# Expert phase reworked: high half transposed by DMA, low half on the PE in fp16, 71 tiles with a static head and remainder

A Trainium2 kernel in raw Bass, reviewed for correctness before it was run.

## The reference

~~~python
import numpy as np
import jax
import jax.numpy as jnp
def _softmax(x, axis=-1):
    return jax.nn.softmax(x, axis=axis)
def _gelu(x):
    return jax.nn.gelu(x, approximate=True)
def _silu(x):
    return jax.nn.silu(x)
def _sigmoid(x):
    return jax.nn.sigmoid(x)
def _layernorm(x, axis=-1, eps=1e-05):
    m = jnp.mean(x, axis=axis, keepdims=True)
    v = jnp.var(x, axis=axis, keepdims=True)
    return (x - m) / jnp.sqrt(v + eps)
def _scatter_add(tgt, idx, src, axis=0):
    return tgt.at[idx].add(src)
def _segment_sum(src, seg, n):
    return jax.ops.segment_sum(src, seg, n)
kernel_name = 'mk_xattn_ffn_d1_seqx_r2_444e0b'
def setup_inputs(seed: int=0):
    np.random.seed(seed)
    _w = jnp.asarray
    def _rec_inputs():
        import jax
        import jax.numpy as jnp
        _rk = jax.random.key(seed)
        x = -0.0003929 + 0.9999 * jax.random.normal(jax.random.fold_in(_rk, 1), (4, 2048, 512), jnp.float32)
        _lenS = 2048 - jax.random.randint(jax.random.fold_in(_rk, 7), (4,), 0, max(1, 2048 // 4) + 1, jnp.int32)
        _lenS2 = 77 - jax.random.randint(jax.random.fold_in(_rk, 8), (4,), 0, max(1, 77 // 4) + 1, jnp.int32)
        _ctx_512P = jax.random.normal(jax.random.fold_in(_rk, 11), (4, 16, 256), jnp.float32)
        _ctx_512c = jax.random.dirichlet(jax.random.fold_in(_rk, 511), 0.3 * jnp.ones((16,), jnp.float32), (4, 77))
        _ctx_512t = jnp.einsum('bsk,bkd->bsd', _ctx_512c, _ctx_512P)
        _ctx_512t = _ctx_512t * jax.lax.rsqrt(jnp.mean(jnp.square(_ctx_512t)) + 1e-12) * 0.953939
        ctx_512 = -1.39393e-06 + 0.999914 * (_ctx_512t + 0.3 * jax.random.normal(jax.random.fold_in(_rk, 611), (4, 77, 256), jnp.float32))
        return (x, ctx_512)
    x, ctx_512 = _rec_inputs()
    def _L0_xattn_setup():
        import jax, jax.numpy as jnp
        import numpy as np
        HEADS = 16
        D_MODEL = 512
        IMG_MODEL = 256
        D_K = D_MODEL // HEADS
        key = jax.random.key(seed)
        ks = jax.random.split(key, 12)
        B, LQ, LKV = (8, 1024, 512)
        s_dm = 1.0 / np.sqrt(D_MODEL)
        s_im = 1.0 / np.sqrt(IMG_MODEL)
        return {'q': jax.random.normal(ks[0], (B, LQ, D_MODEL), jnp.float32), 'k': jax.random.normal(ks[1], (B, LKV, IMG_MODEL), jnp.float32), 'v': jax.random.normal(ks[2], (B, LKV, IMG_MODEL), jnp.float32), 'Wq': jax.random.normal(ks[3], (D_MODEL, D_MODEL), jnp.float32) * s_dm, 'bq': jnp.zeros((D_MODEL,), jnp.float32), 'Wk': jax.random.normal(ks[4], (IMG_MODEL, D_MODEL), jnp.float32) * s_im, 'bk': jnp.zeros((D_MODEL,), jnp.float32), 'Wv': jax.random.normal(ks[5], (IMG_MODEL, D_MODEL), jnp.float32) * s_im, 'bv': jnp.zeros((D_MODEL,), jnp.float32), 'Wo': jax.random.normal(ks[6], (D_MODEL, D_MODEL), jnp.float32) * s_dm, 'bo': jnp.zeros((D_MODEL,), jnp.float32)}
    _L0_xattn_all = _L0_xattn_setup()
    _L0_xattn_in = {k: v for k, v in _L0_xattn_all.items() if k in ('Wq', 'bq', 'Wk', 'bk', 'Wv', 'bv', 'Wo', 'bo')}
    del _L0_xattn_all
    def _L0_ffn_setup():
        import jax, jax.numpy as jnp
        import numpy as np
        B, S, H, E = (2, 4096, 512, 8)
        SCALE = 0.5
        key = jax.random.key(seed)
        k1, k2 = jax.random.split(key)
        x = jax.random.normal(k1, (B, S, H), dtype=jnp.float32)
        gate_w = jax.random.normal(k2, (E, H), dtype=jnp.float32) * 0.02
        coeff = SCALE * (1.0 + 0.05 * jnp.arange(E, dtype=jnp.float32))
        expert_w = coeff[:, None, None] * jnp.eye(H, dtype=jnp.float32)
        return {'x': x, 'gate_w': gate_w, 'expert_w': expert_w}
    _L0_ffn_all = _L0_ffn_setup()
    _L0_ffn_in = {k: v for k, v in _L0_ffn_all.items() if k in ('gate_w', 'expert_w')}
    del _L0_ffn_all
    return {'x': x, 'ctx_512': ctx_512, 'L0_xattn_Wq': _L0_xattn_in['Wq'], 'L0_xattn_bq': _L0_xattn_in['bq'], 'L0_xattn_Wk': _L0_xattn_in['Wk'], 'L0_xattn_bk': _L0_xattn_in['bk'], 'L0_xattn_Wv': _L0_xattn_in['Wv'], 'L0_xattn_bv': _L0_xattn_in['bv'], 'L0_xattn_Wo': _L0_xattn_in['Wo'], 'L0_xattn_bo': _L0_xattn_in['bo'], 'L0_ffn_gate_w': _L0_ffn_in['gate_w'], 'L0_ffn_expert_w': _L0_ffn_in['expert_w']}
def reference(x, ctx_512, L0_xattn_Wq, L0_xattn_bq, L0_xattn_Wk, L0_xattn_bk, L0_xattn_Wv, L0_xattn_bv, L0_xattn_Wo, L0_xattn_bo, L0_ffn_gate_w, L0_ffn_expert_w):
    import jax
    import jax.numpy as jnp
    def _L0_xattn_ref(q, k, v, Wq, bq, Wk, bk, Wv, bv, Wo, bo):
        import jax, jax.numpy as jnp
        import numpy as np
        HEADS = 16
        D_MODEL = 512
        IMG_MODEL = 256
        D_K = D_MODEL // HEADS
        B, LQ, _ = q.shape
        LKV = k.shape[1]
        qh = (q @ Wq + bq).reshape(B, LQ, HEADS, D_K).transpose(0, 2, 1, 3)
        kh = (k @ Wk + bk).reshape(B, LKV, HEADS, D_K).transpose(0, 2, 1, 3)
        vh = (v @ Wv + bv).reshape(B, LKV, HEADS, D_K).transpose(0, 2, 1, 3)
        scale = 1.0 / np.sqrt(D_K)
        scores = jnp.einsum('bhqd,bhkd->bhqk', qh, kh) * scale
        attn = jax.nn.softmax(scores, axis=-1)
        out = jnp.einsum('bhqk,bhkd->bhqd', attn, vh)
        concat = out.transpose(0, 2, 1, 3).reshape(B, LQ, D_MODEL)
        return concat @ Wo + bo
    def _L0_ffn_ref(x, gate_w, expert_w):
        import jax, jax.numpy as jnp
        import numpy as np
        B, S, H, E = (2, 4096, 512, 8)
        SCALE = 0.5
        scores = jnp.einsum('bsh,eh->bse', x, gate_w)
        chosen = jnp.argmax(scores, axis=-1)
        onehot = jax.nn.one_hot(chosen, gate_w.shape[0], dtype=x.dtype)
        expert_out = jnp.einsum('bsh,efh->bsef', x, expert_w)
        return x + jnp.einsum('bsef,bse->bsf', expert_out, onehot)
    x = x + _L0_xattn_ref(_layernorm(x, axis=-1), ctx_512, ctx_512, L0_xattn_Wq, L0_xattn_bq, L0_xattn_Wk, L0_xattn_bk, L0_xattn_Wv, L0_xattn_bv, L0_xattn_Wo, L0_xattn_bo)
    x = x + _L0_ffn_ref(_layernorm(x, axis=-1), L0_ffn_gate_w, L0_ffn_expert_w)
    return x
_drawn_inputs = setup_inputs
def setup_inputs(seed=0):
    import zlib
    import numpy as np
    out = dict(_drawn_inputs(seed))
    spreads = {'L0_xattn_bq': (0.0, 0.389),
     'L0_xattn_bk': (0.0, 0.8),
     'L0_xattn_bv': (0.0, 0.1),
     'L0_xattn_bo': (0.0, 0.1)}
    factors = {'L0_ffn_gate_w': 2.778}
    for name, (base, spread) in spreads.items():
        noise = np.random.default_rng([zlib.crc32(name.encode()), seed]).standard_normal(out[name].shape)
        drawn = base * np.exp(spread * noise) if base else spread * noise
        out[name] = jnp.asarray(drawn.astype(out[name].dtype))
    for name, factor in factors.items():
        out[name] = (out[name] * factor).astype(out[name].dtype)
    return out
~~~

## The kernel before

This version passed the check below.

Parts that the change does not touch are left out, as marked.

~~~python
import math
from contextlib import ExitStack
import concourse.bass as bass
from concourse import mybir
F32, F32R, F16, BF16, I32 = (mybir.dt.float32, mybir.dt.float32r, mybir.dt.float16,
                             mybir.dt.bfloat16, mybir.dt.int32)
ALU = mybir.AluOpType
ACT = mybir.ActivationFunctionType
X = mybir.AxisListType.X
P = 128
B, LQ, DM = 4, 2048, 512
LK, DC = 77, 256
H = 16
DK = DM // H
E = 8
EPS = 1e-5
KT = DM // P
CT = DC // P
HG = P // DK
TPC = 4
CH = TPC * P
NCHUNK = B * LQ // CH
CPB = NCHUNK // B
P_DVE = 2
KR = 3 * DK + 1
VR = 96
VC = DK + 1
NTOK = B * LQ
REGION = NTOK + P
ROW = DM + 3
C_RSTD, C_NMR, C_ID = DM, DM + 1, DM + 2
NTILE = NTOK // P + E
UNROLL = 8
SCALE = 1.0 / float(DK) ** 0.5
TOP = 16384.0
TOP_QK = 2048.0
ROW_ONE = 16384.0
def order(text):
    names = [(w.rstrip("0123456789"), w) for w in text.split()]
    return [(kind, *(int(d) for d in w[len(kind):])) for kind, w in names]
STEPS = order("""
    T0 T1 NM C0 T2 C1 T3 O0 C2 S00 S01 Q0 S02 S03 O1 S10 M00 C3 S11 M01 Q1 S12 PV0 S13 M02 GC M03 M10 S20 S21 M11 M12
    O2 M13 S22 S23 Q2 R S30 S31 PV1 M20 Q3 S32 M21 S33 M22 PV2 M23 O3 M30 GX PV3 M31 M32 M33
""")
VECTOR = order("""
    T0 T1 NM C0 T2 C1 K T3 O0 B0 P00 P01 C2 Q0 O1 M00 B1 L0 C3 M01 L1 P10 P11 L2 Q1 M02 GC M03 L3 M10 M11 H P20 LE P21
    M12 V00 V01 O2 M13 B2 Q2 R V10 V11 M20 SL P30 Q3 V20 M21 M22 M23 V21 P31 O3 M30 B3 GX VE V30 M31 M32 M33 V31
""")
SCALAR = order("""
    T0 T1 C0 T2 C1 T3 S00 S01 C2 Q0 S02 S03 C3 S10 S11 Q1 S12 S13 EX0 S20 S21 S22 S23 Q2 X0 S30 S31 Q3 S32 X1 X2 S33 X3
""")
GPSIMD = order("""
    A0 A1 A2 P02 P03 A3 P12 P13 F P22 P23 P32 P33 G D
""")
STEPS_FIRST = order("""
    CX0 CX1 K0 K1 K2 K3 T0 AT T1 T2 AB CG DV0 T3 DV1 Q0 BT M00 M01 Q1 M02 DV2 M03 M10 M11 BB Q2 Q3 M12 M13 M20 DV3 M21
    M22 M23 M30 M31 M32 M33
""")
VECTOR_FIRST = order("""
    VC0 Z KZ VC1 CM CB ST0 ST1 GM ST2 ST3 MQ0 BQ SA MQ1 MQ2 MQ3 OM0 MK MA L0 AR OM1 L1 AS T0 T1 L2 GT T2 WQ0 T3 OM2
    OM3 L3 BM WQ1 Q0 M00 KL BR LE WQ2 M01 Q1 M02 M03 WQ3 BS M10 GS M11 DV0 Q2 DV1 Q3 M12 M13 M20 M21 M22 M23 M30 M31
    M32 M33
""")
SCALAR_FIRST = order("""
    PZ0 CA KE0 KE1 KE2 KE3 XN0 XN1 XN2 T0 T1 T2 XN3 WQ0 T3 KH BV WQ1 Q0 WQ2 PZ1 WQ3 Q1 X0 DV0 Q2 DV1 Q3 EX0 X1 DV2 X2
    EX1 WO0 X3
""")
GPSIMD_FIRST = order("""
    LN VO KC F KD
""")
STEPS_ZERO = order("""
    GY NM DW0 T0 T1 T2 T3 S00 S01 DW1 DW2 S02 DW3 S03 Q0 S10 S11 M00 PV0 M01 S12 M02 Q1 S13 S20 DT M03 S21 M10 PV1 S22
    M11 M12 S23 Q2 M13 DG S30 S31 Q3 M20 M21 DB S32 M22 S33 M23 PV2 M30 DK M31 GX M32 M33 PV3
""")
VECTOR_ZERO = order("""
    GY NM DV2 DW0 DV3 T0 T1 WO0 T2 T3 P00 P01 DW1 DW2 CV L0 DW3 Q0 WO1 M00 P10 L1 V00 M01 M02 Q1 P11 V01 L2 P20 DT M03
# ... lines 77 to 79 left out
SCALAR_ZERO = order("""
# ... lines 81 to 83 left out
GPSIMD_ZERO = order("""
    P02 P03 P12 P13 P22 F P23 P32 P33 TR A0 A1 A2 A3
""")
STEPS_LAST = order("""
# ... lines 88 to 90 left out
VECTOR_LAST = order("""
# ... lines 92 to 94 left out
SCALAR_LAST = order("""
# ... lines 96 to 98 left out
STEPS_END = order("""
    C0 C1 C2 C3 E30 O0 E31 GC E32 O1 R E33 O2 E40 E41 O3 E42 E43 E50 E51 E52 E53 E60 E61 E62 E63 E70 E71 E72 E73
""")
VECTOR_END = order("""
    C0 C1 C2 C3 E30 O0 B0 E31 GC H E32 O1 B1 R PD SL E33 TA O2 B2 E40 E41 O3 B3 VE TB E42 E43 E50 E51 E52 E53
    E60 E61 E62 E63 E70 E71 E72 E73
""")
SCALAR_END = order("""
    C0 C1 C2 C3 E30 E31 E32 E33 E40 E41 E42 E43 E50 E51 E52 E53 E60 E61 E62 E63 E70 E71 E72 E73
""")
FRONT, CORE, TAIL = {"T", "Q", "M", "GX"}, {"NM", "S", "PV", "P", "V", "K", "A"}, {"C", "O", "GC", "R", "B", "H", "VE", "SL", "G", "D"}
NEXT = {"X", "L", "LE", "F"}
SUMS = {"EX"}
BANKED = {"T", "C", "NM", "Q", "M", "O", "GX", "GC", "R", "E", "DW", "DT", "DG", "DB", "DK", "GY"}
SPLIT = {"T", "C", "Q", "E", "DG"}
WB, SB = 4, 2
def steps_of(front, core, tail, new=False, table=STEPS, sums=False):
    return [s for s in table if (s[0] in FRONT and front) or (s[0] in CORE and core) or (s[0] in TAIL and tail)
            or (s[0] in NEXT and new) or (s[0] in SUMS and sums)]
assert VECTOR.index(("GC",)) < VECTOR.index(("GX",))
assert STEPS[-1] == ("M", KT - 1, TPC - 1)
for _pe, _dve, _act in ((STEPS, VECTOR, SCALAR), (STEPS_FIRST, VECTOR_FIRST, SCALAR_FIRST),
                        (STEPS_ZERO, VECTOR_ZERO, SCALAR_ZERO), (STEPS_LAST, VECTOR_LAST, SCALAR_LAST), (STEPS_END, VECTOR_END, SCALAR_END)):
    for _kinds, _table in ((BANKED, _dve), (SPLIT, _act)):
        assert [s for s in _pe if s[0] in _kinds] == [s for s in _table if s[0] in _kinds]
STARTS = {id(STEPS): (STEPS_FIRST, STEPS_ZERO), id(VECTOR): (VECTOR_FIRST, VECTOR_ZERO),
          id(SCALAR): (SCALAR_FIRST, SCALAR_ZERO), id(GPSIMD): (GPSIMD_FIRST, GPSIMD_ZERO)}
ENDINGS = {id(STEPS): (STEPS_LAST, STEPS_END), id(VECTOR): (VECTOR_LAST, VECTOR_END),
           id(SCALAR): (SCALAR_LAST, SCALAR_END)}
class Chunk:
# ... lines 129 to 133 left out
    def static(self):
        return isinstance(self.b, int)
    @property
    def n(self):
# ... lines 138 to 144 left out
    def is_(self, k):
        return self.static and self.n == k
    @property
    def before_loop(self):
        return self.static and self.n <= 0
    def steps(self, table=STEPS):
        i = self.n if self.static else 1
        if i >= NCHUNK - 1 and id(table) in ENDINGS:
            return ENDINGS[id(table)][i - NCHUNK + 1]
        if i < 1:
            return STARTS[id(table)][i + 1]
        return steps_of(i < NCHUNK - 1, i < NCHUNK, True, i < NCHUNK - 2, table, not self.static)
    def number(self, what, kinds):
        own = [s for s in self.steps() if s[0] in kinds]
        first, second, full = (len([s for s in t if s[0] in kinds])
                               for t in (STEPS_FIRST, STEPS_ZERO, steps_of(True, True, True)))
        k = own.index(what)
        if self.is_(-1):
            return k
        if self.is_(0):
            return first + k
        if self.is_(NCHUNK):
            before = len([s for s in STEPS_LAST if s[0] in kinds])
            return first + second + full * (NCHUNK - 2) + before + k
        return (self.n - 1) * full + (first + second + k)
def build(nc, x, ctx, Wq, bq, Wk, bk, Wv, bv, Wo, bo, gate_w, expert_w, out):
    es = ExitStack()
    sems = {}
    def sb(name, shape, dt=F32, stack=es):
        return stack.enter_context(nc.sbuf_tensor(name, shape, dt))
    def sem(name):
        if name not in sems:
            sems[name] = es.enter_context(nc.semaphore(name))
        return sems[name]
    def wait_alone(eng, name, value):
        eng.wait_ge(sem(name), value)
        eng.sem_inc(sem("waited_alone"))
    def steps(eng, name):
        n = [0]
        def do(ins):
            n[0] += 1
            ins.then_inc(sem(name), 1)
            eng.wait_ge(sem(name), n[0])
        return do
    rows = nc.dram_tensor("rows_by_expert", [E * REGION + 2 * P, ROW], F32)
    rows = rows.ap()
    out_rows = out.rearrange("b s d -> (b s) d")
    ident = sb("ident", [P, P])
    base = sb("base", [P, E])
    inv = sb("inv", [P, 8])
    scl = sb("scl", [P, 8])
    S_K, S_WQ, S_V, S_WO, S_G, S_WG, S_E = range(7)
    er_pre = sb("er_pre", [P, KT, DM])
    mx_e = sb("mx_e", [P, 1])
    mx_1 = sb("mx_1", [1, 1])
    mx_2 = sb("mx_2", [1, 1], BF16)
    e_sum = sb("e_sum", [P, 2 * E])
    pows = sb("pows", [P, 2, TPC])
    pay = sb("pay", [P, 2, TPC, ROW])
    mv2 = sb("mv2", [P, TPC, 2])
    ve2 = sb("ve2", [P, TPC])
    slot = sb("slot", [P, 2, TPC], I32)
    attention = ExitStack()
    def sa(name, shape, dt=F32):
        return sb(name, shape, dt, attention)
    wo = [sa(f"wo_{s}", [P, KT, DM], F16) for s in ("hi", "lo")]
    gt = [sa(f"gate_{s}", [P, KT, E], F16) for s in ("hi", "lo")]
    wg = [sa(f"wogate_{s}", [P, KT, E], F16) for s in ("hi", "lo")]
    k_nat = [sa(f"k_nat_{s}", [P, KT, B + 1, LK], F16) for s in ("hi", "lo")]
    k_next = sa("k_next", [P, H, LK], F16)
    k_now = sa("k_now", [P, H, LK], F16)
    k_cur = sa("k_cur", [P, KT, HG * LK], F16)
    v_now = [sa(f"v_now_{s}", [VR, H, VC], F16) for s in ("hi", "lo")]
    v_all = [sa(f"v_all_{s}", [VR, B, H, VC], F16) for s in ("hi", "lo")]
    tri = sa("tri", [P, P], BF16)
    ones = sa("ones", [P, P], BF16)
    bo_rep = sa("bo_rep", [P, DM])
    bq_s = sa("bq_s", [P, KT])
    gate_c = sa("gate_c", [P, E])
    exp_scale = sa("exp_scale", [P, 1])
    inv_y = sa("inv_y", [P, 1])
    inv_gc = sa("inv_gc", [P, 1])
    weight8 = sa("weight8", [P, E])
    token = sa("token", [P, TPC])
    bst = sa("bst", [P, TPC, 6])
    mv = sa("mv", [P, TPC, 2])
    ve = sa("ve", [P, TPC])
    rstd = sa("rstd", [P, TPC])
    std = sa("std", [P, 2, TPC])
    nmr = sa("nmr", [P, TPC])
    negmax = sa("negmax", [P, TPC, H])
# ... lines 236 to 242 left out
    low = -(-nc.sbuf_base // 64) * 64
    place = {"q_st": 0, "spare": 16384, "pp": 32768, "pf": 49152, "cc": 57344, "cT": 65536, "nmT": 73728, "xt3": 75776,
             "experts": 83968, "end": 149504}
    assert low + place["end"] <= nc.sbuf_usable_end
    SLOT = 2 * KT * DM * 2
    def at(name, shape, dt, where, more=0):
# ... lines 249 to 251 left out
    xt = [slot_at(f"xt_{c}", [P, TPC, DM], F32, k) for c, k in ((0, 1), (1, 2), (2, 0))]
    xt.append(at("xt_3", [P, TPC, DM], F32, "xt3"))
    xn = slot_at("xn", [P, TPC, DM], F32, 3)
    xnT = [slot_at(f"xnT_{s}", [P, KT, CH], F16, 4, n * SLOT // 2) for n, s in enumerate(("hi", "lo"))]
    q = [slot_at(f"q_{s}", [P, KT, CH], F16, 5 + n) for n, s in enumerate(("hi", "lo"))]
    wq = [slot_at(f"wq_{s}", [P, KT, DM], F16, 7, n * SLOT // 2) for n, s in enumerate(("hi", "lo"))]
    er = [slot_at(f"er_{e}", [P, KT, DM], F32, e + 1) for e in range(E - 1)] + [er_pre]
    e_w = slot_at("e_w", [P, E, 2, KT, DM], F16, 0)
    xv = x.rearrange("b (c t p) d -> (b c) p t d", t=TPC, p=P)
    def row_factors(m, pool, do):
        par = m.slot % 2
        wait_alone(pool, "ln2_stats", m.n + 1)
        do(nc.gpsimd.tensor_tensor(pay[:, par, :, C_RSTD], ve2[:], pows[:, 0, :], ALU.pow))
        do(nc.gpsimd.tensor_tensor(mv2[:, :, 1], mv2[:, :, 0], pay[:, par, :, C_RSTD], ALU.mult))
        nc.gpsimd.tensor_scalar(pay[:, par, :, C_NMR], mv2[:, :, 1], -1.0, None, ALU.mult)\
            .then_inc(sem("pay_stats"), 1)
    def scatter(m, pool):
# ... lines 269 to 271 left out
        for t in range(TPC):
            nc.gpsimd.indirect_dma_start(
                out=rows, out_offset=bass.IndirectOffsetOnAxis(ap=slot[:, par, t:t + 1], axis=0),
                in_=pay[:, par, t, :], in_offset=None).then_inc(sem(f"scattered{par}"), 16)
    def load_keys(eng, b, dst, name, parts=range(3)):
        for part in parts:
            half = part // 2
            for j in range(HG):
                src = k_nat[half][j * DK:(j + 1) * DK, :, bass.ds(b, 1), :].rearrange("p g a s -> p (g a) s")
                eng.dma_start(dst[part * DK:(part + 1) * DK, j:H:HG, :], src).then_inc(sem(name), 16)
    def build_k(tt, b):
        for j in range(HG):
# ... lines 284 to 289 left out
    def copy_v(b):
        for dst, src in zip(v_now, v_all):
            ins = nc.vector.tensor_copy(dst[:], src[:, bass.ds(b, 1), :, :].rearrange("p a h k -> p (a h) k"))
        ins.then_inc(sem("v_built"), 1)
    row = at("row", [P, UNROLL, ROW], F32, "cc")
    tab = at("tab", [P, 2, NTILE], I32, "q_st", 16384 - 576)
    def load_rows(sp, t, u):
        first = sp.value_load(tab[0:1, 0, bass.ds(t, 1)], min_val=0, max_val=E * REGION)
        sp.dma_start(row[:, u, :], rows[bass.ds(first, P), :]).then_inc(sem(f"row_in{u}"), 16)
    with ExitStack() as st:
        q_st = at("q_st", [P, H, CH], F16, "q_st")
        nmT = at("nmT", [H, CH], F16, "nmT")
        pf = at("pf", [LK, HG, CH], F32, "pf")
        pp = [at(f"p_{s}", [VR, 2, HG, CH], F16, "pp", n * 8192) for n, s in enumerate(("hi", "lo"))]
        cc = at("cc", [P, TPC, DM], F32, "cc")
        cT = [at(f"cT_{s}", [P, KT, CH], F16, "cT", n * 4096) for n, s in enumerate(("hi", "lo"))]
        used_up = [0]
        def late(name, shape, dt=F32):
            size = 4 * math.prod(shape[1:])
            used_up[0] += -(-size // 32) * 32
            assert used_up[0] <= 16384 - 576
            return at(name, shape, dt, "q_st", used_up[0] - -(-size // 32) * 32)
        zrow = late("zrow", [P, ROW])
# ... lines 313 to 317 left out
        jump = late("jump", [P, E])
        tile = late("tile", [P, NTILE])
        start = late("start", [P, NTILE])
        which = late("which", [P, NTILE])
        ge = late("ge", [P, NTILE, E])
        moved = late("moved", [P, NTILE, E])
        padf = late("padf", [P, E])
        pads = late("pads", [P, E], I32)
        sbank = [st.enter_context(nc.psum_tensor(f"scoresT{c}", [P, 512], F32)) for c in range(SB)]
        obank = [st.enter_context(nc.psum_tensor(f"pv{c}", [P, 512], F32)) for c in range(2)]
        wbank = [st.enter_context(nc.psum_tensor(f"work{c}", [P, 512], F32)) for c in range(WB)]
        blk = st.enter_context(nc.Block())
        def spare(name, shape, dt, where):
            return at(name, shape, dt, "spare", where)
        raw_q = at("raw_q", [P, KT, DM], F32, "cc")
        raw_o = at("raw_o", [P, KT, DM], F32, "xt3")
        woT = at("woT", [P, KT, DM], F32, "cT")
        cx = at("cx", [LK, B, DC], F32, "pf")
        raw_k = at("raw_k", [P, CT, DM], F32, "pf", 4096)
        kf = at("kf", [P, KT, B, LK], F32, "q_st")
        raw_v = spare("raw_v", [P, CT, DM], F32, 0)
# ... lines 339 to 347 left out
        BQ, BK, BO, BV = range(4)
# ... lines 349 to 367 left out
        def piece(p):
            return pieces[bass.ds(2 * p, 2), :, :].rearrange("a p h -> p a h")
        full = steps_of(True, True, True)
        assert len([st_ for st_ in full if st_[0] in BANKED]) % WB == 0
        def use(i, *what):
            return i.number(what, BANKED)
        def bank_of(i, *what):
            j = i if i.static else Chunk(0, 1)
            return wbank[j.number(what, BANKED) % WB]
        def iterations(eng, iteration):
            iteration(Chunk(0, -1))
            iteration(Chunk(0, 0))
            with eng.Fori(0, B - 1) as b:
                for c in range(CPB):
                    iteration(Chunk(b, c + 1))
            for c in range(CPB):
                iteration(Chunk(B - 1, c + 1))
        def has_ln(i):
            return not i.static or i.n + 2 < NCHUNK
        class OwnCount:
            def __init__(self, per):
                self.per, self.before, self.done, self.base = per, 0, 0, 0
            def begin(self, i):
                if not i.static:
                    if i.c == 1:
                        self.before += self.done
                    else:
                        assert self.done == self.per, self.done
                    self.base = (i.n - 1) * self.per + self.before
                else:
# ... lines 398 to 400 left out
            def value(self):
                return self.base + self.done
        def p_lo(tt, eng, i, g, j):
            wait_alone(eng, "exp_done", H * i.n + g * HG + j + 1 + SB)
            return tt.tensor_tensor(pp[1][0:LK, g % 2, j, :], pf[:, j, :], pp[0][0:LK, g % 2, j, :], ALU.subtract)
        @blk.sync
        def _(sp):
            def load(dst, src, name):
                sp.dma_start(dst, src).then_inc(sem(name), 16)
            def prologue():
# ... lines 411 to 419 left out
                load(bo_rep[:], bo.rearrange("(a n) -> a n", a=1).to_broadcast([P, DM]), "ld_bo_rep")
                with nc.allow_non_contiguous_dma(reason="two bias vectors by feature"):
                    load(bvec[:, BV, :], bv.rearrange("(t p) -> p t", p=P), "ld_bias")
                    load(bvec[:, BO, :], bo.rearrange("(t p) -> p t", p=P), "ld_bias")
# ... lines 424 to 427 left out
            def stack_queries(i, g):
                if i.is_(-1) and g >= 2:
                    return
                if g % 2 and not i.is_(-1):
                    wait_alone(sp, "scores_ready", H * i.n + (g + 1) * HG)
                if g % 2 or i.static:
# ... lines 434 to 447 left out
            def iteration(i):
                if not i.is_(-1) and not i.is_(NCHUNK):
                    sp.wait_ge(sem("work_used"), use(i, "NM") + 1)
                    sp.dma_start(q_st[3 * DK:KR, :, :], nmT[:])\
# ... lines 452 to 487 left out
        def _(pool):
# ... lines 489 to 508 left out
            def prologue():
# ... lines 510 to 517 left out
                do(nc.gpsimd.memset(k_now[:], ROW_ONE))
                pool.nop().then_inc(sem("k_now_clear"), 1)
            def value_ones():
                pool.wait_ge(sem("v_zero"), 2)
                nc.gpsimd.memset(v_all[0][:, :, :, DK], 1.0).then_inc(sem("v_clear"), 1)
            def rank_tables():
# ... lines 524 to 533 left out
                nc.gpsimd.iota(token[:], pattern=[[P, TPC]], base=0, channel_multiplier=1,
                               allow_small_or_imprecise_dtypes=True).then_inc(sem("tables_ready"), 1)
            def first_stacks():
                pool.wait_ge(sem("k_now_clear"), 1)
# ... lines 538 to 585 left out
            do(nc.gpsimd.memset(zrow[:, C_ID:C_ID + 1].bitcast(I32), 1 << 20))
            pool.nop().then_inc(sem("e_consts"), 1)
            nc.gpsimd.dma_start(rows[E * REGION:E * REGION + P, :], zrow[:]).then_inc(sem("padded"), 16)
            pool.wait_ge(sem("pads_ready"), 1)
# ... lines 590 to 600 left out
        def _(pe):
            HL = ((0, 0), (1, 0), (0, 1))
# ... lines 603 to 635 left out
            def scale_step(kind):
                if kind == "AT":
                    pe.wait_ge(sem("ma_ready"), 2)
                    nc.tensor.transpose(scale_bank[0:2, 0:P], ma[:], ident[:]).then_inc(sem("a_turned"), 1)
                if kind == "AB":
                    pe.wait_ge(sem("ones_ready"), 1)
# ... lines 642 to 644 left out
                if kind == "BT":
                    pe.wait_ge(sem("mb_ready"), 1)
                    pe.wait_ge(sem("scale_a"), 1)
                    nc.tensor.transpose(scale_bank[0:4, 0:P], mb[:], ident[:]).then_inc(sem("b_turned"), 1)
                if kind == "BB":
                    pe.wait_ge(sem("diag_b"), 1)
                    nc.tensor.matmul(scale_bank[:, P:P + 4], ones[0:4, :], diag_b[:], start=True, stop=True)\
                        .then_inc(sem("b_spread"), 1)
            first = {"CX": context, "CG": gate, "K": keys, "DV": value_heads}
            def product(dst, a, bm, first=True, final=True):
                for n, (ia, ib) in enumerate(HL):
                    ins = nc.tensor.matmul(dst, a[ia], bm[ib], start=first and n == 0, stop=final and n == 2)
# ... lines 657 to 678 left out
            def values(i, g):
                G = KT * i.n + g
# ... lines 681 to 804 left out
        def _(act):
# ... lines 806 to 818 left out
            def keys(g):
# ... lines 820 to 822 left out
                nc.scalar.activation(kf[:, g, :, :], wbank[g][:, 0:B * LK].rearrange("p (b s) -> p b s", b=B),
                                     ACT.Identity, bias=bvec[:, BK, g:g + 1]).then_inc(sem("k_drained"), 1)
            def first_rows(t):
                normalised_x(Chunk(0, 0), t)
# ... lines 827 to 844 left out
            def bias_columns():
                act.wait_ge(sem("ld_bias"), 2 * 16)
                nc.scalar.activation(bmat[:], bvec[:, BO:BV + 1, :].unsqueeze(3).to_broadcast([P, 2, KT, P]),
                                     ACT.Copy).then_inc(sem("bmat_ready"), 1)
            act.nop().then_inc(sem("exp_done"), SB)
            def normalised_x(n, t):
                if t == 0:
                    act.wait_ge(sem("factors_ready"), n.n + 1)
                nc.scalar.activation(xn[:, t, :], xt[n.slot][:, t, :], ACT.Identity, scale=rstd[:, t:t + 1],
                                     bias=nmr[:, t:t + 1]).then_inc(sem("xn_ready"), 1)
            def sum_piece(i, k):
                par = sum_par(i, k)
# ... lines 857 to 860 left out
                else:
                    loads = 1 if i.before_loop else i.b * (CPB // 2) + (i.c + 1) // 2 + 1
                    act.wait_ge(sem(f"e_pre{par}"), 16 * loads)
                if not i.before_loop or k >= 2:
                    act.wait_ge(sem("e_summed"), sum_number(i, k) - 1)
# ... lines 866 to 868 left out
            def iteration(i):
                for kind, *at in i.steps(SCALAR):
# ... lines 871 to 898 left out
                    elif kind == "S":
                        g, j = at
                        G = KT * i.n + g
# ... lines 902 to 910 left out
                        nc.scalar.activation(pp[0][0:LK, g % 2, j, :], sbank[n % SB][0:LK, :], ACT.Exp,
                                             scale=exp_scale[0:LK, :]).then_inc(sem("exp_done"), 1)
            prologue()
            iterations(act, iteration)
        @blk.vector
        def _(dve):
# ... lines 917 to 920 left out
            def do(ins):
                mark(ins)
                dve.wait_ge(sem("dve_step"), own.value())
            dve.nop().then_inc(sem("stack_built"), 1)
            dve.nop().then_inc(sem("normalised"), 2)
            dve.nop().then_inc(sem("values_ready"), 4)
            dve.nop().then_inc(sem("pay_stats"), 1)
            dve.nop().then_inc(sem("p_lo_ready"), HG)
            dve.nop().then_inc(sem("p_lo_pool"), HG)
            def ln_stats(n, t):
                if t == 0:
# ... lines 932 to 935 left out
            def ln_end(n):
# ... lines 937 to 942 left out
                nc.vector.tensor_scalar(ve[:], mv[:, :, 1], EPS, None, ALU.add).then_inc(sem("ln_stats"), 1)
            def lo(i, kind, *what):
                dve.wait_ge(sem("hi_ready"), i.number((kind, *what), SPLIT) + 1)
                ps = bank_of(i, kind, *what)
# ... lines 947 to 1041 left out
            def tiles_of_experts(i):
                once(nc.vector.tensor_tensor(ntf[:], base[:], region[:], ALU.subtract))
                once(nc.vector.tensor_scalar(ntf[:], ntf[:], float(P - 1), None, ALU.add))
                once(nc.vector.tensor_copy(nti[:], ntf[:]))
# ... lines 1046 to 1051 left out
            def table(i):
                every = [P, NTILE, E]
                once(nc.vector.tensor_tensor(ge[:], tile[:].unsqueeze(2).to_broadcast(every),
                                             cum[:].unsqueeze(1).to_broadcast(every), ALU.is_ge))
# ... lines 1056 to 1095 left out
            XY = mybir.AxisListType.XY
            early = steps(dve, "dve_prep")
            def absmax(dst, src, axis=XY):
                return nc.vector.tensor_reduce(dst, src, axis, ALU.max, apply_absolute_value=True)
            def clear(half):
                return nc.vector.memset(half[:], 0.0)
            def low(dst, src, scale, hi):
                return nc.vector.scalar_tensor_tensor(out=dst, in0=src, scalar=scale, in1=hi, op0=ALU.mult,
                                                      op1=ALU.subtract)
            def clear_small():
                nc.vector.memset(zero[:], 0.0).then_inc(sem("zero_ready"), 1)
# ... lines 1107 to 1118 left out
            def gate_mean():
                dve.wait_ge(sem("ld_gate"), 16)
                early(nc.vector.tensor_reduce(gmean[:], g8[:], X, ALU.add))
                early(nc.vector.tensor_scalar(gmean[:], gmean[:], 1.0 / DM, None, ALU.mult))
                nc.vector.tensor_scalar(g8[:], g8[:], gmean[:, 0:1], None, ALU.subtract).then_inc(sem("gate_centred"), 1)
            def gate_copy():
                dve.wait_ge(sem("g_filled"), 1)
# ... lines 1126 to 1154 left out
            def reduced(top, ps, diag, name):
                early(nc.vector.tensor_reduce(top[:], ps, X, ALU.max))
                n = top.shape[0]
                nc.vector.tensor_scalar(diag[:], ident[0:n, 0:n], top[:], None, ALU.mult).then_inc(sem(name), 1)
            def powers(c, src):
                early(nc.vector.tensor_scalar(bound[:, c], src, 1e-25, None, ALU.max))
# ... lines 1161 to 1224 left out
                dve.wait_ge(sem("v_split"), B)
                copy_v(0)
            def output_weight(k):
                dve.wait_ge(sem("wo_hi"), k + 1)
                low(wo[1][:, k, :], raw_o[:, k, :], scl[:, S_WO:S_WO + 1], wo[0][:, k, :]).then_inc(sem("wo_lo"), 1)
            def gate_sums():
                n = 0
                dve.wait_ge(sem("work_used"), use(Chunk(0, 0), "DK") + 1)
                early(nc.vector.scalar_tensor_tensor(out=gx[:, n], in0=gx[:, n], scalar=inv[:, S_G:S_G + 1],
                                                     in1=gate_c[:].unsqueeze(1).to_broadcast([P, TPC, E]),
                                                     op0=ALU.mult, op1=ALU.add))
            first = {"Z": clear_small, "CB": context, "VC": clear_values, "KZ": clear_keys, "GM": gate_mean, "GT": gate_copy,
                     "CM": context_max, "BQ": bias_max, "ST": first_stats, "SA": first_stats_end, "MQ": query_max,
                     "MK": key_max, "MA": a_maxima, "AR": a_reduced, "AS": a_scales, "WQ": query_weight, "KL": key_lo, "OM": output_max, "BM": b_maxima,
                     "BR": b_reduced, "BS": b_scales, "GS": gate_split, "DV": value_lo, "CV": first_values,
                     "WO": output_weight, "GB": gate_sums}
            own_parts = {
                "P": lambda i, g, j: p_lo(nc.vector, dve, i, g, j).then_inc(sem("p_lo_ready"), 1), "V": normalise, "B": ln2_stats, "VE": ln2_end, "H": one_hot, "SL": slots,
                "PD": pad_rows, "TA": tiles_of_experts, "TB": table,
                "L": lambda i, t: ln_stats(i.plus(2), t), "LE": lambda i: ln_end(i.plus(2)),
            }
            def iteration(i):
                own.begin(i)
                for kind, *at in i.steps(VECTOR):
                    if kind in first:
                        first[kind](*at)
                    elif kind in SPLIT:
                        lo(i, kind, *at)
                    elif kind in BANKED:
                        banked(i, kind, *at).then_inc(sem("work_used"), 1)
                    elif kind == "K":
                        if i.slot == CPB - 1 and not i.is_(NCHUNK - 1):
                            dve.wait_ge(sem("work_used"), use(i.plus(-1), "M", KT - 1, TPC - 1) + 1)
                            build_k(nc.vector, i.plus(1).batch)
                    else:
                        own_parts[kind](i, *at)
                        if (kind, *at) == ("V", KT - 1, 1) and i.slot == CPB - 1 and not i.is_(NCHUNK - 1):
                            copy_v(i.plus(1).batch)
            iterations(dve, iteration)
    U = UNROLL
    with ExitStack() as st:
        xn2 = at("xn2", [P, U, DM], F32, "q_st", 16384)
        x2T = [at(f"x2T_{s}", [P, 2, KT, P], F16, "pf", n * 2048) for n, s in enumerate(("hi", "lo"))]
        res = at("res", [P, U, DM], F32, "pp")
        tbank = [st.enter_context(nc.psum_tensor(f"mt{i}", [P, 512], F32)) for i in range(2)]
        obank2 = [st.enter_context(nc.psum_tensor(f"mo{i}", [P, 512], F32)) for i in range(2)]
        blk = st.enter_context(nc.Block())
        assert NTILE % U == 0
        def tiles(eng, body):
            with eng.Fori(0, NTILE // U - 1) as k:
                for u in range(U):
                    body(k * U + u, k, u)
            for u in range(U):
                body(NTILE - U + u, NTILE // U - 1, u)
        def has(t):
            return not isinstance(t, int) or t < NTILE
        @blk.sync
        def _(sp):
            with sp.Fori(1, NTILE // U) as k:
                for u in range(U):
                    sp.wait_ge(sem(f"out{u}"), 16 * k)
                    load_rows(sp, k * U + u, u)
        @blk.gpsimd
        def _(pool):
            def add(t, u):
                wait_alone(pool, "xn2_ready", t + 1)
                nc.gpsimd.tensor_tensor(row[:, u, 0:DM], row[:, u, 0:DM], xn2[:, u, :], ALU.add)\
                    .then_inc(sem("sum_ready"), 1)
            def body(t, k, u):
                if has(t + 1):
                    add(t + 1, (u + 1) % U)
                wait_alone(pool, "res_ready", t + 1 + 2)
                nc.gpsimd.indirect_dma_start(
                    out=out_rows, out_offset=bass.IndirectOffsetOnAxis(ap=row[:, u, C_ID:C_ID + 1].bitcast(I32), axis=0),
                    in_=res[:, u, :], in_offset=None, bounds_check=NTOK - 1, oob_is_err=False)\
                    .then_inc(sem(f"out{u}"), 16)
            add(0, 0)
            tiles(pool, body)
            for u in range(U):
                wait_alone(pool, f"out{u}", 16 * (NTILE // U))
        @blk.tensor
        def _(pe):
            HL = ((0, 0), (1, 0), (0, 1))
            def tr(t, u):
                pe.wait_ge(sem("xn2_ready"), t + 1)
                pe.wait_ge(sem("t_used"), t + 1)
                for k in range(KT):
                    ins = nc.tensor.transpose(tbank[u % 2][:, k * P:(k + 1) * P], xn2[:, u, k * P:(k + 1) * P],
                                              ident[:])
                ins.then_inc(sem("t_filled"), 1)
            def mm(t, u):
                e = pe.value_load(tab[0:1, 1, bass.ds(t, 1)], min_val=0, max_val=E - 1)
                pe.wait_ge(sem("t_used"), t + 1 + 2)
                pe.wait_ge(sem("res_ready"), t + 1)
                for k in range(KT):
                    for n, (ia, ib) in enumerate(HL):
                        w = e_w[:, bass.ds(e, 1), ib, k, :].rearrange("p a n -> p (a n)")
                        ins = nc.tensor.matmul(obank2[u % 2][:, :], x2T[ia][:, u % 2, k, :], w,
                                               start=k == 0 and n == 0, stop=k == KT - 1 and n == 2)
                ins.then_inc(sem("o_filled"), 1)
            def body(t, k, u):
                if has(t + 1):
                    tr(t + 1, (u + 1) % U)
                mm(t, u)
            tr(0, 0)
            tiles(pe, body)
        @blk.scalar
        def _(act):
            act.nop().then_inc(sem("o_filled"), 2)
            def body(t, k, u):
                act.wait_ge(sem("t_filled"), t + 1)
                act.wait_ge(sem("o_filled"), t + 1)
                nc.scalar.activation(x2T[0][:, u % 2, :, :], tbank[u % 2][:, :].rearrange("p (k n) -> p k n", k=KT),
                                     ACT.Copy).then_inc(sem("t_hi"), 1)
            tiles(act, body)
        @blk.vector
        def _(dve):
            dve.nop().then_inc(sem("t_used"), 2)
            dve.nop().then_inc(sem("res_ready"), 2)
            def norm(t, loads, u):
                dve.wait_ge(sem(f"row_in{u}"), 16 * loads)
                nc.vector.tensor_scalar(xn2[:, u, :], row[:, u, 0:DM], row[:, u, C_RSTD:C_RSTD + 1],
                                        row[:, u, C_NMR:C_NMR + 1], ALU.mult, ALU.add).then_inc(sem("xn2_ready"), 1)
            def lo(t, u):
                dve.wait_ge(sem("t_hi"), t + 1)
                nc.vector.tensor_tensor(x2T[1][:, u % 2, :, :], tbank[u % 2][:, :].rearrange("p (k n) -> p k n", k=KT),
                                        x2T[0][:, u % 2, :, :], ALU.subtract).then_inc(sem("t_used"), 1)
            def body(t, k, u):
                if has(t + 2):
                    norm(t + 2, k + (u + 2) // U + 1, (u + 2) % U)
                if has(t + 1):
                    lo(t + 1, (u + 1) % U)
                dve.wait_ge(sem("o_filled"), t + 1 + 2)
                dve.wait_ge(sem("sum_ready"), t + 1)
                nc.vector.scalar_tensor_tensor(out=res[:, u, :], in0=obank2[u % 2][:, :], scalar=inv[:, S_E:S_E + 1],
                                               in1=row[:, u, 0:DM], op0=ALU.mult, op1=ALU.add)\
                    .then_inc(sem("res_ready"), 1)
            norm(0, 1, 0)
            norm(1, 1, 1)
            lo(0, 0)
            tiles(dve, body)
    attention.close()
    es.close()
_INS = ['x', 'ctx_512', 'L0_xattn_Wq', 'L0_xattn_bq', 'L0_xattn_Wk', 'L0_xattn_bk', 'L0_xattn_Wv', 'L0_xattn_bv',
        'L0_xattn_Wo', 'L0_xattn_bo', 'L0_ffn_gate_w', 'L0_ffn_expert_w']
def kernel(**inputs):
    import numpy as _np
    import concourse.bacc as _bacc
    from concourse.bass_utils import run_bass_kernel_spmd as _run
    nc = _bacc.Bacc("TRN2", target_bir_lowering=False, num_devices=1)
    arrays, args = {}, []
    for name in _INS:
        a = _np.ascontiguousarray(inputs[name])
        arrays[f"in_{name}"] = a
        args.append(nc.dram_tensor(f"in_{name}", a.shape, mybir.dt.from_np(a.dtype), kind="ExternalInput").ap())
    args.append(nc.dram_tensor("out_0", (B, LQ, DM), F32, kind="ExternalOutput").ap())
    build(nc, *args)
    r = _run(nc, [arrays], core_ids=[0])
    return _np.asarray(r.results[0]["out_0"])
~~~

## The change

The second phase multiplies each 128-row tile by its expert's weights. The change takes the fp32 PE transposes out. ScalarE writes the fp16 high half of the normalised rows and the sync queue transposes it by DMA, while VectorE forms the low half, the PE transposes it in fp16 and ScalarE drains it. The tile count drops to the true maximum of 71, so the loop gets a static first group and a static remainder of seven, and row reloads run a few tiles behind their stores.

~~~diff
--- before.py
+++ after.py
@@ -28,10 +28,12 @@
 NTOK = B * LQ
 REGION = NTOK + P
 ROW = DM + 3
 C_RSTD, C_NMR, C_ID = DM, DM + 1, DM + 2
-NTILE = NTOK // P + E
+NTILE = NTOK // P + E - 1
 UNROLL = 8
+TB = 4
+LAG = 3
 SCALE = 1.0 / float(DK) ** 0.5
 TOP = 16384.0
 TOP_QK = 2048.0
 ROW_ONE = 16384.0
@@ -189,8 +191,9 @@
     rows = nc.dram_tensor("rows_by_expert", [E * REGION + 2 * P, ROW], F32)
     rows = rows.ap()
     out_rows = out.rearrange("b s d -> (b s) d")
     ident = sb("ident", [P, P])
+    ident_h = sb("ident_h", [P, P], F16)
     base = sb("base", [P, E])
     inv = sb("inv", [P, 8])
     scl = sb("scl", [P, 8])
     S_K, S_WQ, S_V, S_WO, S_G, S_WG, S_E = range(7)
@@ -1263,32 +1266,50 @@
             iterations(dve, iteration)
     U = UNROLL
     with ExitStack() as st:
         xn2 = at("xn2", [P, U, DM], F32, "q_st", 16384)
-        x2T = [at(f"x2T_{s}", [P, 2, KT, P], F16, "pf", n * 2048) for n, s in enumerate(("hi", "lo"))]
+        x2 = [at(f"x2_{s}", [P, TB, DM], F16, "pf", n * 4096) for n, s in enumerate(("hi", "lo"))]
+        x2T_hi = at("x2T_hi", [P, TB, KT, P], F16, "xt3")
+        x2T_lo = at("x2T_lo", [P, 2, KT, P], F16, "xt3", 4096)
         res = at("res", [P, U, DM], F32, "pp")
-        tbank = [st.enter_context(nc.psum_tensor(f"mt{i}", [P, 512], F32)) for i in range(2)]
+        tbank = [st.enter_context(nc.psum_tensor(f"mt{i}", [P, 512], F16)) for i in range(2)]
         obank2 = [st.enter_context(nc.psum_tensor(f"mo{i}", [P, 512], F32)) for i in range(2)]
         blk = st.enter_context(nc.Block())
-        assert NTILE % U == 0
+        assert 0 < NTILE % U and U % TB == 0
         def tiles(eng, body):
-            with eng.Fori(0, NTILE // U - 1) as k:
+            for u in range(U):
+                body(u, 0, u)
+            with eng.Fori(1, NTILE // U) as k:
                 for u in range(U):
                     body(k * U + u, k, u)
-            for u in range(U):
-                body(NTILE - U + u, NTILE // U - 1, u)
+            for u in range(NTILE % U):
+                body(NTILE - NTILE % U + u, NTILE // U, u)
         def has(t):
             return not isinstance(t, int) or t < NTILE
         @blk.sync
         def _(sp):
-            with sp.Fori(1, NTILE // U) as k:
-                for u in range(U):
-                    sp.wait_ge(sem(f"out{u}"), 16 * k)
-                    load_rows(sp, k * U + u, u)
+            def transpose(t, u):
+                wait_alone(sp, "x2_hi", t + 1)
+                sp.dma_start(x2T_hi[:, u % TB, :, :], x2[0][:, u % TB, :], transpose=True)\
+                    .then_inc(sem(f"x2T_in{u % TB}"), 16)
+            def body(t, k, u):
+                if has(t + TB - 1):
+                    transpose(t + TB - 1, (u + TB - 1) % U)
+                if isinstance(t, int) and t < LAG:
+                    return
+                if not has(t - LAG + U):
+                    return
+                v = (u - LAG) % U
+                wait_alone(sp, f"out{v}", 16 * (k + (u - LAG) // U + 1))
+                load_rows(sp, t - LAG + U, v)
+            for t in range(TB - 1):
+                transpose(t, t)
+            tiles(sp, body)
         @blk.gpsimd
         def _(pool):
             def add(t, u):
                 wait_alone(pool, "xn2_ready", t + 1)
+                pool.wait_ge(sem("x2_hi"), t + 1)
                 nc.gpsimd.tensor_tensor(row[:, u, 0:DM], row[:, u, 0:DM], xn2[:, u, :], ALU.add)\
                     .then_inc(sem("sum_ready"), 1)
             def body(t, k, u):
                 if has(t + 1):
@@ -1300,69 +1321,88 @@
                     .then_inc(sem(f"out{u}"), 16)
             add(0, 0)
             tiles(pool, body)
             for u in range(U):
-                wait_alone(pool, f"out{u}", 16 * (NTILE // U))
+                wait_alone(pool, f"out{u}", 16 * -(-(NTILE - u) // U))
         @blk.tensor
         def _(pe):
-            HL = ((0, 0), (1, 0), (0, 1))
             def tr(t, u):
-                pe.wait_ge(sem("xn2_ready"), t + 1)
+                pe.wait_ge(sem("x2_lo"), t + 1)
                 pe.wait_ge(sem("t_used"), t + 1)
                 for k in range(KT):
-                    ins = nc.tensor.transpose(tbank[u % 2][:, k * P:(k + 1) * P], xn2[:, u, k * P:(k + 1) * P],
-                                              ident[:])
+                    ins = nc.tensor.transpose(tbank[u % 2][:, k * P:(k + 1) * P], x2[1][:, u % TB, k * P:(k + 1) * P],
+                                              ident_h[:])
                 ins.then_inc(sem("t_filled"), 1)
-            def mm(t, u):
+            def mm(t, k8, u):
                 e = pe.value_load(tab[0:1, 1, bass.ds(t, 1)], min_val=0, max_val=E - 1)
+                pe.wait_ge(sem(f"x2T_in{u % TB}"), 16 * (k8 * (U // TB) + u // TB + 1))
                 pe.wait_ge(sem("t_used"), t + 1 + 2)
                 pe.wait_ge(sem("res_ready"), t + 1)
                 for k in range(KT):
-                    for n, (ia, ib) in enumerate(HL):
+                    for n, (turned, ib) in enumerate(((x2T_hi[:, u % TB, k, :], 0), (x2T_lo[:, u % 2, k, :], 0),
+                                                      (x2T_hi[:, u % TB, k, :], 1))):
                         w = e_w[:, bass.ds(e, 1), ib, k, :].rearrange("p a n -> p (a n)")
-                        ins = nc.tensor.matmul(obank2[u % 2][:, :], x2T[ia][:, u % 2, k, :], w,
+                        ins = nc.tensor.matmul(obank2[u % 2][:, :], turned, w,
                                                start=k == 0 and n == 0, stop=k == KT - 1 and n == 2)
                 ins.then_inc(sem("o_filled"), 1)
             def body(t, k, u):
                 if has(t + 1):
                     tr(t + 1, (u + 1) % U)
-                mm(t, u)
+                mm(t, k, u)
+            pe.wait_ge(sem("ident_h_ready"), 1)
             tr(0, 0)
             tiles(pe, body)
         @blk.scalar
         def _(act):
-            act.nop().then_inc(sem("o_filled"), 2)
+            act.nop().then_inc(sem("o_filled"), 2 + TB)
+            def hi(t, loads, u):
+                act.wait_ge(sem(f"row_in{u}"), 16 * loads)
+                act.wait_ge(sem("o_filled"), t + 1 + 2)
+                nc.scalar.activation(x2[0][:, u % TB, :], row[:, u, 0:DM], ACT.Identity,
+                                     scale=row[:, u, C_RSTD:C_RSTD + 1], bias=row[:, u, C_NMR:C_NMR + 1])\
+                    .then_inc(sem("x2_hi"), 1)
+            def lo(t, u):
+                act.wait_ge(sem("t_filled"), t + 1)
+                act.wait_ge(sem("o_filled"), t + 1 + TB)
+                nc.scalar.activation(x2T_lo[:, u % 2, :, :], tbank[u % 2][:, :].rearrange("p (k n) -> p k n", k=KT),
+                                     ACT.Copy).then_inc(sem("t_used"), 1)
             def body(t, k, u):
-                act.wait_ge(sem("t_filled"), t + 1)
-                act.wait_ge(sem("o_filled"), t + 1)
-                nc.scalar.activation(x2T[0][:, u % 2, :, :], tbank[u % 2][:, :].rearrange("p (k n) -> p k n", k=KT),
-                                     ACT.Copy).then_inc(sem("t_hi"), 1)
+                if has(t + 1):
+                    lo(t + 1, (u + 1) % U)
+                if has(t + TB - 1):
+                    hi(t + TB - 1, k + (u + TB - 1) // U + 1, (u + TB - 1) % U)
+            for t in range(TB - 1):
+                hi(t, 1, t)
+            lo(0, 0)
             tiles(act, body)
         @blk.vector
         def _(dve):
             dve.nop().then_inc(sem("t_used"), 2)
             dve.nop().then_inc(sem("res_ready"), 2)
+            nc.vector.tensor_copy(ident_h[:], ident[:]).then_inc(sem("ident_h_ready"), 1)
             def norm(t, loads, u):
                 dve.wait_ge(sem(f"row_in{u}"), 16 * loads)
                 nc.vector.tensor_scalar(xn2[:, u, :], row[:, u, 0:DM], row[:, u, C_RSTD:C_RSTD + 1],
                                         row[:, u, C_NMR:C_NMR + 1], ALU.mult, ALU.add).then_inc(sem("xn2_ready"), 1)
             def lo(t, u):
-                dve.wait_ge(sem("t_hi"), t + 1)
-                nc.vector.tensor_tensor(x2T[1][:, u % 2, :, :], tbank[u % 2][:, :].rearrange("p (k n) -> p k n", k=KT),
-                                        x2T[0][:, u % 2, :, :], ALU.subtract).then_inc(sem("t_used"), 1)
+                dve.wait_ge(sem("x2_hi"), t + 1)
+                dve.wait_ge(sem("xn2_ready"), t + 1)
+                nc.vector.tensor_tensor(x2[1][:, u % TB, :], xn2[:, u, :], x2[0][:, u % TB, :], ALU.subtract)\
+                    .then_inc(sem("x2_lo"), 1)
             def body(t, k, u):
+                if has(t + 3):
+                    norm(t + 3, k + (u + 3) // U + 1, (u + 3) % U)
                 if has(t + 2):
-                    norm(t + 2, k + (u + 2) // U + 1, (u + 2) % U)
-                if has(t + 1):
-                    lo(t + 1, (u + 1) % U)
-                dve.wait_ge(sem("o_filled"), t + 1 + 2)
+                    lo(t + 2, (u + 2) % U)
+                dve.wait_ge(sem("o_filled"), t + 1 + 2 + TB)
                 dve.wait_ge(sem("sum_ready"), t + 1)
                 nc.vector.scalar_tensor_tensor(out=res[:, u, :], in0=obank2[u % 2][:, :], scalar=inv[:, S_E:S_E + 1],
                                                in1=row[:, u, 0:DM], op0=ALU.mult, op1=ALU.add)\
                     .then_inc(sem("res_ready"), 1)
-            norm(0, 1, 0)
-            norm(1, 1, 1)
-            lo(0, 0)
+            for t in range(3):
+                norm(t, 1, t)
+            for t in range(2):
+                lo(t, t)
             tiles(dve, body)
     attention.close()
     es.close()
 _INS = ['x', 'ctx_512', 'L0_xattn_Wq', 'L0_xattn_bq', 'L0_xattn_Wk', 'L0_xattn_bk', 'L0_xattn_Wv', 'L0_xattn_bv',
~~~

## The check

The check is the build for the chip, then a run in the instruction-level simulator with its race detector on. The run must end, and the outputs must be finite and agree with the reference within bounds. The ways it can end:

A. it passes
B. a data race: two accesses to the same memory (SBUF, PSUM or DRAM) that nothing orders, a PSUM bank conflict among them
C. a semaphore race: a wait that different increments can meet, or an increment or clear that is not ordered with a wait and can change what the wait sees
D. deadlock or hang: instructions wait on each other for ever, whether the build finds the cycle, the simulator stops, or the run times out
E. NaN or inf turns up in an output or on the way
F. wrong values: finite, but they differ from the reference by more than the check allows
G. a read of memory that was never written or still holds another tile's data, or an access out of bounds
H. the build refuses the kernel: no space, an operand or instruction that the hardware rules do not allow, or a check of the builder such as low-precision accumulation
I. the chip stops the program with an error

## The review, before the run

**Tile count.** The per-expert ceilings sum to at most (8192 + 8·127)/128 = 71.9, so 71 tiles suffice. `tiles` covers 0–7, then k = 1..7 (8–63), then 64–70. `tab` shrinks to 568 bytes inside its 576.

**Sync queue.** Transposes 0–2 come first, then `t + TB - 1` up to 70, which makes 71. Reloads start at t = 3 with tile 8 and end at t = 65 with tile 70. In the dynamic part the largest reload is 63 + 5 = 68, so `has` returning True there is harmless. The wait `16 * (k + (u - LAG) // U + 1)` is the store of tile t−3, which used the same slot. The final Pool wait gives 9 stores for u = 0..6 and 8 for u = 7, which is right.

**`o_filled`.** The ScalarE nop gives 6 and each `mm` adds 1.
- `hi(t)` waits for t+3, so `mm(t-4)` is done. That `mm` waited for `x2T_in` and, through `t_used`, for the low half. So the DMA read of `x2[0]`, VectorE's read of it, the PE's read of `x2[1]` and the matmul's read of `x2T_hi` are all over.
- ScalarE `lo(t)` waits for t+5, so `mm(t-2)` has released `x2T_lo[t%2]`.
- VectorE waits for t+7, which is `mm(t)`.

**`t_used`.** VectorE's nop gives 2 and ScalarE now adds the rest. The first ScalarE increment needs `t_filled`, hence `tr(0)`, hence the nop, so the two sources are ordered. `tr(t)` at t+1 needs `lo(t-2)`, and `mm(t)` at t+3 needs `lo(t)`. `res_ready` is unchanged in form.

**`x2T_in`.** Tile 8k+u is number 2k + u//4 on its slot, as the wait says. Transpose t+4 follows `hi(t+4)`, hence `mm(t)`, so one DMA is in flight per semaphore.

**`row` and `xn2`.** Pool's add overwrites `row`, and now also waits for `x2_hi`, so ScalarE has read it. The reload waits for the store, which follows `res`, which follows the add. `xn2`'s eight slots are covered by the same chain, and VectorE's `lo(t)` precedes `mm(t)`.

**Deadlock.** In body t, `tr(t+1)` needs `hi(t+1)`, which needs `mm(t-3)`. `lo(t+1)` and `hi(t+3)` need `mm(t-1)`. `norm(t+3)` needs a reload issued in body t−2, after store t−5. Every dependency points backwards, and the prologues start with rows 0–7 already requested by the first block.

**Space.** `x2` fills `pf` exactly (49152–57344). `x2T_hi` and `x2T_lo` take 6144 of `xt3`'s 8192 bytes. `row` ends at 73824, below `xt3`. `ident_h` adds 256 bytes before `low`. The visible tensors come to about 61.7 KB against 63,488 if 208 KiB is usable, so this is tight but plausible.

**Numerics.** High is fp16 of ScalarE's result and low is `xn2 - hi`, so their sum is still `xn2` to the same precision. The product order is hi·hi, lo·hi, hi·lo, as before.

**PE transpose.** Input, identity and output are all F16, unit step and even length. The Trainium skill's PSUM page says a 2-byte transpose places every element correctly in that case and that ScalarE may read any dtype from PSUM.

**Least trusted.**
- `tbank` is now `[P, 512], F16`, only 1 KiB. If the allocator does not round PSUM tensors up to a bank, `mt0` and `mt1` share one. `tr(t+1)` needs only `lo(t-1)`, so the PE would write that bank while ScalarE `lo(t)` reads it. PSUM allocation that gives disjoint bank ranges closes this; it is the likelier behaviour, but no line here shows it.
- `x2T_hi[:, u % TB, :, :]` receives a `[128, 512]` source with `transpose=True`. The operand must be read as out[p, k, n] = in[n, 128k + p]. The Trainium skill's DMA page allows 2-byte data into SBUF from the sync queue, with partitions a multiple of 16 and 32-byte alignment, and all of these hold. Only one queue transposes, so two streams cannot corrupt each other.

Chances: A 66%, B 10%, C 2%, D 3%, E 1%, F 7%, G 2%, H 8%, I 1%.

Forecast: A

## The result

The version passed the check. It also gave the right result on a Trainium2 chip.

## Which parts matter

Each of these was run through the same check:

- the change without its part at lines 1291 to 1317 (from `nc.gpsimd.tensor_tensor(row[:, u, 0:DM], row[:, u, 0:DM], xn2[:, u, :]`) of the kernel before: was refused by the build ("AssertionError: transpose output must match lhsT dtype out.dtype=float16 lhsT.dtype=float32 /   line 1420, in kernel: build(nc, *args) /   line 1325, in build: @blk.tensor")

## Why

The version passed the check and gave the right result on a chip. What follows is how the visible lines order the risky places. Most of the orderings rest on reading and were not tested one by one.

**High half, `x2[0]` and `x2T_hi`, four slots.** ScalarE's `hi(t)` waits `act.wait_ge(sem("o_filled"), t + 1 + 2)`. The nop supplies `2 + TB` = 6 and each `mm` adds one, so a value of t+3 means `mm(t-4)` has finished. That `mm` had waited for its own `x2T_in` and, through `t_used`, for the low half. So the transposing DMA and VectorE have finished reading the slot, and the PE has finished with `x2T_hi`. The next transpose waits for `x2_hi`, so it inherits the same order, and each `x2T_in` semaphore has one DMA in flight.
- A wait one lower would by itself name only `mm(t-5)`, one tile short of the four slots. ScalarE's `lo(t-2)`, which comes just before `hi(t)` in program order from tile 3 on, waits for the same value t+3, so the order would still hold through it. Not run.
- A nop of only 2 would hang. In code order ScalarE's `hi(0)` comes first and waits for 3. The next increment comes from the PE's `mm(0)`, which needs `x2T_in0`, whose DMA needs `x2_hi` from `hi(0)`. Not run.

**Low half, `x2[1]`, `tbank` and `x2T_lo`.** `tr(t)` waits for t+1 on `t_used`, which is ScalarE's `lo(t-2)`, so each of the two `tbank` tensors has been drained before it is refilled. `lo(t)` waits for t+5 on `o_filled`, which is `mm(t-2)`. VectorE and ScalarE both increment `t_used`. ScalarE's first increment needs `t_filled`, hence `tr(0)`, which itself needs VectorE's nop.

**`row`.** Pool's add overwrites columns that ScalarE now reads too. The new `pool.wait_ge(sem("x2_hi"), t + 1)` orders the two; with only the old `xn2_ready` wait nothing would for tiles 0 and 1. From tile 2 on, Pool has already waited for `res(t-2)`, which VectorE issues after its `lo(t)` has waited for the same `x2_hi`. Not run. The reload waits for `16 * (k + (u - LAG) // U + 1)`. At t = 8 (k = 1, u = 0) the slot is 5 and the value 16, which is tile 5's store.

**Counts.** Seventy-one tiles are eight in the static head, 56 in the loop and seven in the remainder. Slots 0 to 6 receive nine stores and slot 7 receives eight, as `16 * -(-(NTILE - u) // U)` says. The old `NTILE // U` would now be 8, so Pool's final waits for slots 0 to 6 would not count the ninth stores. Not run.

**Dtypes.** This is the only part for which a left-out run decides. With lines 1291 to 1317 kept as before, the fp32 transpose of `xn2` met an F16 `tbank`, and the build refused: "transpose output must match lhsT dtype out.dtype=float16 lhsT.dtype=float32". So the F16 bank and the F16 input `x2[1]` belong together; the message does not speak of the identity. That run stopped at the build, so it tells nothing about the waits in the same lines.

**Numerics.** `lo` is `xn2` minus the high half actually stored. A rounding difference between ScalarE and VectorE therefore goes into the low half rather than being lost. The DMA transpose's layout into `[P, KT, P]` is confirmed by the correct output.

**Not settled.** The PSUM addresses of the two 1 KiB `tbank` tensors are not printed. If they shared a bank, `tr(t+1)` and `lo(t)` would be unordered on it. The pass with the race detector on makes that unlikely without showing the allocation. The handover of the `xt3` bytes from the first block is also not traced here.

## On a chip

The Trainium skill's DMA page describes transposing DMAs corrupting one another in flight, silently on trn2, when two descriptor streams transpose at once. In the code shown only the sync queue issues transposes, and the chip run gave the right result.

## The review in hindsight

The review was right. The deciding step was counting `o_filled` against its new offset: "`hi(t)` waits for t+3, so `mm(t-4)` is done", which closes the reuse of all the four-slot buffers at once. Its check that the two sources of `t_used` are ordered closed the main semaphore suspicion.

Two places were left untraced. The review does not trace the reuse of the `res` slots, each of which a store eight tiles back reads. The order exists: `norm(t)` waits for a reload that waits for that store, and it precedes `res(t)` on VectorE. It checked that the new tensors fit inside `xt3` but not what ends the first block's use of those bytes.

The doubt about the two `tbank` tensors sharing a bank was fair, since no printed line gives their addresses. The space estimate could not be finished from the printed lines and was marked as such.

## What to carry to other kernels

When a pipeline gains stages, write each wait as "iteration t minus n is done", with the nop's initial count included, and compare n with the number of slots of every buffer that the wait protects. When an engine becomes a new reader of a buffer, look for whoever overwrites that buffer in place and check that it waits for the new reader as well, directly or through another wait, from the first iteration on. Change a PE transpose's input and output dtypes together, since the build refuses a mismatch.
